# A change to a kernel

A Trainium2 kernel in Tile. Each change is traced through the code before it is run; then its result is given, and at the end why.

## The inputs

From the reference program:

~~~python
kernel_name = 'mk_gnn_preln_d1_gnn_r8_954763'
_drawn_inputs = setup_inputs
def setup_inputs(seed: int=0):
    np.random.seed(seed)
    _w = jnp.asarray
    def _rec_inputs():
        import jax
        import jax.numpy as jnp
        _gk = jax.random.key(seed)
        x = -0.000202 + 1 * jax.random.normal(jax.random.fold_in(_gk, 1), (12500, 128), jnp.float32)
        src = jax.random.randint(jax.random.fold_in(_gk, 2), (400000,), 0, 12500, jnp.int32)
        dst = jax.random.randint(jax.random.fold_in(_gk, 3), (400000,), 0, 12500, jnp.int32)
        _o = jnp.argsort(dst, stable=True)
        src = src[_o]
        dst = dst[_o]
        return (x, src, dst)
    x, src, dst = _rec_inputs()
    def _L0_gnn_setup():
        import jax, jax.numpy as jnp
        import numpy as np
        N_NODES = 6250
        N_EDGES = 100000
        DIM = 128
        BN_EPS = 1e-05
        key = jax.random.key(seed)
        ks = jax.random.split(key, 12)
        d = DIM
        s = 1.0 / np.sqrt(d)
        x = jax.random.normal(ks[0], (N_NODES, d), dtype=jnp.float32)
        edge_index = jax.random.randint(ks[1], (2, N_EDGES), 0, N_NODES, dtype=jnp.int64)
        W_msg = jax.random.uniform(ks[2], (d, d), jnp.float32, -s, s)
        b_msg = jax.random.uniform(ks[3], (d,), jnp.float32, -s, s)
        sa = 1.0 / np.sqrt(2 * d)
        W_att = jax.random.uniform(ks[4], (2 * d, 1), jnp.float32, -sa, sa)
        b_att = jax.random.uniform(ks[5], (1,), jnp.float32, -sa, sa)
        W_ih = jax.random.uniform(ks[6], (3 * d, d), jnp.float32, -s, s)
        b_ih = jax.random.uniform(ks[7], (3 * d,), jnp.float32, -s, s)
        W_hh = jax.random.uniform(ks[8], (3 * d, d), jnp.float32, -s, s)
        b_hh = jax.random.uniform(ks[9], (3 * d,), jnp.float32, -s, s)
        gamma = jnp.ones((d,), jnp.float32)
        beta = jnp.zeros((d,), jnp.float32)
        return {'x': x, 'edge_index': edge_index, 'W_msg': W_msg, 'b_msg': b_msg, 'W_att': W_att, 'b_att': b_att, 'W_ih': W_ih, 'b_ih': b_ih, 'W_hh': W_hh, 'b_hh': b_hh, 'gamma': gamma, 'beta': beta}
    _L0_gnn_all = _L0_gnn_setup()
    _L0_gnn_in = {k: v for k, v in _L0_gnn_all.items() if k in ('W_msg', 'b_msg', 'W_att', 'b_att', 'W_ih', 'b_ih', 'W_hh', 'b_hh', 'gamma', 'beta')}
    del _L0_gnn_all
    return {'x': x, 'src': src, 'dst': dst, 'L0_gnn_W_msg': _L0_gnn_in['W_msg'], 'L0_gnn_b_msg': _L0_gnn_in['b_msg'], 'L0_gnn_W_att': _L0_gnn_in['W_att'], 'L0_gnn_b_att': _L0_gnn_in['b_att'], 'L0_gnn_W_ih': _L0_gnn_in['W_ih'], 'L0_gnn_b_ih': _L0_gnn_in['b_ih'], 'L0_gnn_W_hh': _L0_gnn_in['W_hh'], 'L0_gnn_b_hh': _L0_gnn_in['b_hh'], 'L0_gnn_gamma': _L0_gnn_in['gamma'], 'L0_gnn_beta': _L0_gnn_in['beta']}
def setup_inputs(seed=0):
    import zlib
    import numpy as np
    out = dict(_drawn_inputs(seed))
    spreads = {'L0_gnn_gamma': (1.0, 0.2), 'L0_gnn_beta': (0.0, 0.1)}
    factors = {'L0_gnn_b_ih': 4.688, 'L0_gnn_b_hh': 4.889}
    for name, (base, spread) in spreads.items():
        noise = np.random.default_rng([zlib.crc32(name.encode()), seed]).standard_normal(out[name].shape)
        drawn = base * np.exp(spread * noise) if base else spread * noise
        out[name] = jnp.asarray(drawn.astype(out[name].dtype))
    for name, factor in factors.items():
        out[name] = (out[name] * factor).astype(out[name].dtype)
    return out
~~~

## The kernel

This version passes the check below.

~~~python
from contextlib import ExitStack
import concourse.bass as bass
import concourse.tile as tile
from concourse import mybir
from concourse._compat import with_exitstack
F32 = mybir.dt.float32
BF16 = mybir.dt.bfloat16
I32 = mybir.dt.int32
AF = mybir.ActivationFunctionType
OP = mybir.AluOpType
PSUM = bass.MemoryType.PSUM
DRAM = bass.MemoryType.DRAM
N = 12500
D = 128
E = 400000
P = 128
NB = -(-N // P)
NBF = N // P
REM = N - NBF * P
NCH = E // P
G = 512
NG = -(-N // G)
TW = 130
LN_EPS = 1e-5
BN_EPS = 1e-5
PER = N // NCH
XB = 44
D0 = XB * P
SL = 64
NT0 = -(-(P // PER * XB + 47) // P)
W = 96
C0 = (D0 - W // 2) // PER
T0 = C0 // P
NT = NCH // P
RT = NCH - NT * P
HH = NB // 2
NSTEP = 16
LAG = 5
K4 = 4
NC4 = -(-(NCH - C0) // K4) * K4
XAHEAD = 4
AHEAD = 8
HOT = [-13 + 7 * i // 2 for i in range(NSTEP // 2)]
CAHEAD = 2
EARLY = 80
def win0(c):
    return min(max(PER * c + 2 - W // 2, D0), N - W)
def rows(ap, offset, dims):
    return bass.AP(tensor=ap.tensor, offset=ap.offset + offset, ap=dims)
@with_exitstack
def gnn_kernel(ctx: ExitStack, tc: tile.TileContext, x, src, dst, w_msg, b_msg, w_att, b_att,
               w_ih, b_ih, w_hh, b_hh, gamma, beta, pairs, out):
    nc = tc.nc
    const = ctx.enter_context(tc.tile_pool(name="const", bufs=1))
    dram = ctx.enter_context(tc.tile_pool(name="dram", bufs=1, space=DRAM))
    table = dram.tile([N, TW], F32, name="table")
    hTd = dram.tile([P, N], F32, name="hTd")
    hnd = dram.tile([P, N], F32, name="hnd")
    lhd = dram.tile([P, XB * 2 * SL], BF16, name="lhd")
    aggd = dram.tile([N + P, D], F32, name="aggd")
    jp = const.tile([P, P], I32, name="jp")
    nc.gpsimd.iota(jp, pattern=[[1, P]], base=0, channel_multiplier=-1)
    ident = const.tile([P, P], F32, name="ident")
    nc.vector.tensor_scalar(ident, jp, 0.0, None, op0=OP.is_equal)
    iw = const.tile([P, W, 2], BF16, name="iw")
    nc.gpsimd.iota(iw, pattern=[[1, W], [0, 2]], base=0, channel_multiplier=0,
                   allow_small_or_imprecise_dtypes=True)
    ilo = const.tile([P, P, 2], BF16, name="ilo")
    nc.gpsimd.iota(ilo, pattern=[[1, P], [0, 2]], base=1, channel_multiplier=0,
                   allow_small_or_imprecise_dtypes=True)
    ihi = const.tile([P, NB, 2], BF16, name="ihi")
    nc.gpsimd.iota(ihi, pattern=[[P, NB], [0, 2]], base=0, channel_multiplier=0,
                   allow_small_or_imprecise_dtypes=True)
    wcat = const.tile([P, TW], F32, name="wcat")
    bcat = const.tile([P, TW], F32, name="bcat")
    nc.vector.memset(bcat, 0.0)
    onec = const.tile([P, 1], F32, name="onec")
    nc.vector.memset(onec, 1.0)
    epsc = const.tile([P, 1], F32, name="epsc")
    nc.vector.memset(epsc, LN_EPS)
    nc.scalar.dma_start(wcat[:, 0:D], w_msg)
    nc.scalar.dma_start(wcat[:, D:D + 1], w_att[0:D, :])
    nc.scalar.dma_start(wcat[:, D + 1:D + 2], w_att[D:2 * D, :])
    nc.scalar.dma_start(bcat[:, 0:D], rows(b_msg, 0, [[0, P], [1, D]]))
    nc.scalar.dma_start(bcat[:, D:D + 1], rows(b_att, 0, [[0, P], [1, 1]]))
    wa2 = const.tile([P, P], F32, name="wa2")
    nc.vector.tensor_copy(wa2, wcat[:, D + 1:D + 2].to_broadcast([P, P]))
    braw = const.tile([P, 6], F32, name="braw")
    gb = const.tile([P, 2], F32, name="gb")
    brz = const.tile([P, 2], F32, name="brz")
    wT = const.tile([P, 6, P], F32, name="wT")
    stats = const.tile([P, NG, 6], F32, name="stats")
    NCNT = XB // 4 + 1
    cnt = const.tile([P, NCNT], F32, name="cnt")
    okay = const.tile([1, 1], I32, name="okay")
    tab = const.tile([P, NB, TW], F32, name="tab")
    dloc = const.tile([P, NC4], BF16, name="dloc")
    sidx = const.tile([P, NCH - C0], I32, name="sidx")
    def group(g):
        return g * G, min(G, N - g * G)
    def blocks(n):
        return [(j, min(P, n - j * P)) for j in range(-(-n // P))]
    with tc.tile_pool(name="edges", bufs=1) as ep, tc.tile_pool(name="ell", bufs=4) as lp4, \
            tc.tile_pool(name="eps", bufs=2, space=PSUM) as eps, \
            tc.tile_pool(name="ln", bufs=3) as lp, \
            tc.tile_pool(name="lps", bufs=3, space=PSUM) as lps:
        smp = ep.tile([P, NT0], I32, name="smp")
        with nc.allow_non_contiguous_dma(reason="one in 128"):
            nc.sync.dma_start(smp, rows(dst, 0, [[P, P], [P * P, NT0]]))
        smf = ep.tile([P, NT0], F32, name="smf")
        nc.vector.tensor_copy(smf, smp)
        sbc = ep.tile([P, NT0 * P], F32, name="sbc")
        for t0 in range(0, NT0, 4):
            ps = eps.tile([P, 4 * P], F32, name="ps")
            n = min(4, NT0 - t0)
            for t in range(n):
                nc.tensor.matmul(ps[:, t * P:(t + 1) * P],
                                 smf[:, t0 + t:t0 + t + 1].to_broadcast([P, P]), ident,
                                 start=True, stop=True)
            nc.scalar.copy(sbc[:, t0 * P:(t0 + n) * P], ps[:, :n * P])
        pcol = ep.tile([P, XB], F32, name="pcol")
        nc.gpsimd.iota(pcol, pattern=[[P, XB]], base=0, channel_multiplier=1,
                       allow_small_or_imprecise_dtypes=True)
        ones = ep.tile([P, P], F32, name="ones")
        nc.vector.memset(ones, 1.0)
        rowf = ep.tile([P, XB], F32, name="rowf")
        rowi = ep.tile([P, XB], I32, name="rowi")
        offf = ep.tile([P, XB], F32, name="offf")
        offi = ep.tile([P, XB], I32, name="offi")
        base = ep.tile([P, XB], F32, name="base")
        nc.gpsimd.iota(base, pattern=[[P // PER, XB]], base=-16, channel_multiplier=0,
                       allow_small_or_imprecise_dtypes=True)
        nc.vector.tensor_scalar(base, base, -1.0, None, op0=OP.max)
        QS = XB // 4
        rts = {}
        def edge_rows(i):
            q = slice(i * QS, i * QS + QS)
            for b in range(q.start, q.stop):
                k0, k1 = max(32 * b - 15, 0), 32 * b + 47
                junk = lp4.tile([P, P], F32, name="junk")
                nc.vector.scalar_tensor_tensor(junk[:, :k1 - k0], sbc[:, k0:k1], pcol[:, b:b + 1],
                                               ones[:, :k1 - k0], op0=OP.is_lt, op1=OP.mult,
                                               accum_out=rowf[:, b:b + 1])
            nc.vector.tensor_add(rowf[:, q], rowf[:, q], base[:, q])
            nc.vector.tensor_scalar(rowf[:, q], rowf[:, q], 0.0, None, op0=OP.max)
            nc.vector.tensor_copy(rowi[:, q], rowf[:, q])
            for b in range(q.start, q.stop):
                rts[b] = lp4.tile([P, P], I32, name="rt", bufs=2 * QS + 2)
                nc.gpsimd.indirect_dma_start(
                    out=rts[b], out_offset=None, in_=dst.rearrange("(r c) -> r c", c=P),
                    in_offset=bass.IndirectOffsetOnAxis(ap=rowi[:, b:b + 1], axis=0))
        def offsets(i):
            q = slice(i * QS, i * QS + QS)
            for b in range(q.start, q.stop):
                junk = lp4.tile([P, P], F32, name="junk")
                nc.vector.scalar_tensor_tensor(junk, rts[b], pcol[:, b:b + 1], ones,
                                               op0=OP.is_lt, op1=OP.mult,
                                               accum_out=offf[:, b:b + 1])
            nc.vector.scalar_tensor_tensor(offf[:, q], rowf[:, q], float(P), offf[:, q],
                                           op0=OP.mult, op1=OP.add)
            nc.vector.tensor_scalar(offf[:, q], offf[:, q], float(E - SL), 2.0,
                                    op0=OP.min, op1=OP.mult)
            nc.vector.tensor_copy(offi[:, q], offf[:, q])
        stack = ep.tile([P, SL], F32, name="stack")
        nc.vector.tensor_add(stack, ident[:, 0:SL], ident[:, SL:P])
        diag = []
        for i in range(2):
            t = ep.tile([P, 4, 2, P], F32, name=f"diag{i}")
            nc.vector.memset(t, 0.0)
            diag.append(t)
        raws = {}
        def edge_slots(i):
            raws[i] = lp4.tile([P, 4, SL, 2], I32, name="raw")
            for j in range(4):
                nc.gpsimd.indirect_dma_start(
                    out=raws[i][:, j, :, :].rearrange("p s t -> p (s t)"), out_offset=None,
                    in_=pairs,
                    in_offset=bass.IndirectOffsetOnAxis(ap=offi[:, 4 * i + j:4 * i + j + 1], axis=0))
        def parts(i):
            raw, dg, b0 = raws[i], diag[i % 2], 4 * i
            hit = lp4.tile([P, 4, SL], F32, name="hit")
            nc.vector.scalar_tensor_tensor(
                hit, raw[:, :, :, 1], 0.0, pcol[:, b0:b0 + 4, None].to_broadcast([P, 4, SL]),
                op0=OP.add, op1=OP.is_equal, accum_out=cnt[:, i:i + 1])
            lo = lp4.tile([P, 4, SL], I32, name="lo")
            nc.vector.tensor_scalar(lo, raw[:, :, :, 0], P - 1, None, op0=OP.bitwise_and)
            for h in range(2):
                r = slice(h * SL, (h + 1) * SL)
                nc.vector.scalar_tensor_tensor(dg[r, :, 0, r], lo[r], 1.0, hit[r],
                                               op0=OP.add, op1=OP.mult)
                nc.vector.tensor_sub(dg[r, :, 1, r], raw[r, :, :, 0], lo[r])
            ps = eps.tile([P, 4 * P], F32, name="ps")
            for j in range(8):
                nc.tensor.matmul(ps[:, j * SL:(j + 1) * SL], dg[:, j // 2, j % 2, :], stack,
                                 start=True, stop=True)
            lh = lp4.tile([P, 4 * P], BF16, name="lhw")
            nc.scalar.copy(lh, ps)
            nc.scalar.dma_start(lhd[:, b0 * P:b0 * P + 4 * P], lh)
        nc.vector.memset(tab[:, NBF, :], 0.0)
        xts = {}
        def load_x(g):
            n0, n = group(g)
            full = n // P
            xts[g] = lp.tile([P, 4, D], F32, name="xt", bufs=XAHEAD + 2)
            nc.sync.dma_start(xts[g][:, 0:full, :],
                              x[n0:n0 + full * P, :].rearrange("(t p) d -> p t d", p=P))
            if n % P:
                nc.sync.dma_start(xts[g][:n % P, full, :], x[n0 + full * P:n0 + n, :])
        for g in range(XAHEAD):
            load_x(g)
        def table_rows(g):
            n0, n = group(g)
            bl = blocks(n)
            nb = len(bl)
            full = n // P
            if g + XAHEAD < NG:
                load_x(g + XAHEAD)
            xt = xts[g]
            mv = lp.tile([P, 4, 2], F32, name="mv")
            for j, k in bl:
                st = lp.tile([P, 6], F32, name="st")
                nc.vector.bn_stats(st[:k], xt[:k, j, :])
                nc.vector.bn_aggr(mv[:k, j, :], st[:k])
            rstd = lp.tile([P, 4, 1], F32, name="rstd")
            nmr = lp.tile([P, 4, 1], F32, name="nmr")
            for j0, j1, k in ((0, full, P), (full, nb, n % P)):
                if j0 == j1:
                    continue
                r = rstd[:k, j0:j1, :]
                nc.scalar.activation(r, mv[:k, j0:j1, 1:2], AF.Sqrt, bias=epsc[:k])
                nc.vector.reciprocal(r, r)
                nc.vector.scalar_tensor_tensor(nmr[:k, j0:j1, :], mv[:k, j0:j1, 0:1], -1.0, r,
                                               op0=OP.mult, op1=OP.mult)
            ht = lp.tile([P, 4, D], F32, name="ht")
            pt = lps.tile([P, G], F32, name="pt")
            for j, k in bl:
                nc.scalar.activation(ht[:k, j, :], xt[:k, j, :], AF.Relu,
                                     bias=nmr[:k, j, :], scale=rstd[:k, j, :])
                nc.tensor.transpose(pt[:, j * P:j * P + k], ht[:k, j, :], ident[:k, :k])
            hT = lp.tile([P, G], F32, name="hT")
            nc.scalar.copy(hT[:, :n], pt[:, :n])
            nc.sync.dma_start(hTd[:, n0:n0 + n], hT[:, :n])
            b0 = n0 // P
            for j0 in range(0, nb, 2):
                pm = lps.tile([P, 2, TW], F32, name="pm")
                for j, k in bl[j0:j0 + 2]:
                    nc.tensor.matmul(pm[:k, j - j0, :], hT[:, j * P:j * P + k], wcat,
                                     start=True, stop=True)
                ks = [k for _, k in bl[j0:j0 + 2]]
                if len(set(ks)) == 1:
                    nc.vector.tensor_add(tab[:ks[0], b0 + j0:b0 + j0 + len(ks), :],
                                         pm[:ks[0], :len(ks), :],
                                         bcat[:ks[0], None, :].to_broadcast([ks[0], len(ks), TW]))
                else:
                    for j, k in bl[j0:j0 + 2]:
                        nc.vector.tensor_add(tab[:k, b0 + j, :], pm[:k, j - j0, :], bcat[:k, :])
            nc.sync.dma_start(table[n0:n0 + full * P, :].rearrange("(t p) d -> p t d", p=P),
                              tab[:, b0:b0 + full, :])
            if n % P:
                nc.sync.dma_start(table[n0 + full * P:n0 + n, :], tab[:n % P, b0 + full, :])
        steps = [(edge_rows, 0), (edge_rows, 1), None, (offsets, 0), (edge_rows, 2), None, None,
                 (offsets, 1), (edge_rows, 3), None, None, (edge_slots, 0), (edge_slots, 1), None,
                 (offsets, 2), None, (parts, 0), (offsets, 3), (edge_slots, 2), None]
        for i in range(3, XB // 4):
            steps += [(edge_slots, i), (parts, i - 2), None] + [None] * (i % 3 == 0)
        steps += [(parts, XB // 4 - 2), (parts, XB // 4 - 1)]
        g = 0
        for s in steps:
            if s is not None:
                s[0](s[1])
            elif g < NG:
                table_rows(g)
                g += 1
        while g < NG:
            table_rows(g)
            g += 1
        w0 = ep.tile([P, NCH - C0], F32, name="w0")
        nc.gpsimd.iota(w0, pattern=[[PER, NCH - C0]], base=PER * C0 + 2 - W // 2,
                       channel_multiplier=0, allow_small_or_imprecise_dtypes=True)
        nc.vector.tensor_scalar(w0, w0, float(D0), float(N - W), op0=OP.max, op1=OP.min)
        if NC4 > NCH - C0:
            nc.vector.memset(dloc[:, NCH - C0:NC4], -1.0)
        for name, e in (("s", src), ("d", dst)):
            nt = NT - T0
            raw = ep.tile([P, nt + 1, P], I32, name="raw_e")
            nc.sync.dma_start(raw[:, 0:nt, :], rows(e, T0 * P * P, [[P, P], [P * P, nt], [1, P]]))
            nc.sync.dma_start(raw[:RT, nt, :], rows(e, NT * P * P, [[P, RT], [1, P]]))
            f = ep.tile([P, nt + 1, P], F32, name="f_e")
            nc.vector.tensor_copy(f[:, 0:nt, :], raw[:, 0:nt, :])
            nc.vector.tensor_copy(f[:RT, nt, :], raw[:RT, nt, :])
            for t0 in range(0, nt + 1, 4):
                ps = eps.tile([P, 4 * P], F32, name="ps")
                n = 0
                for t in range(t0, min(t0 + 4, nt + 1)):
                    k = P if t < nt else RT
                    nc.tensor.transpose(ps[:, n:n + k], f[:k, t, :], ident[:k, :k])
                    n += k
                c = (T0 + t0) * P - C0
                o = max(0, -c)
                cs = slice(c + o, c + n)
                if name == "s":
                    nc.vector.tensor_copy(sidx[:, cs], ps[:, o:n])
                else:
                    nc.vector.tensor_sub(dloc[:, cs], ps[:, o:n], w0[:, cs])
        ge = ep.tile([P, NCH - C0], F32, name="ge")
        dl = dloc[:, 0:NCH - C0]
        nc.vector.tensor_scalar(ge, dl, 0.0, None, op0=OP.is_ge)
        nc.vector.scalar_tensor_tensor(w0, dl, float(W), ge, op0=OP.is_lt, op1=OP.mult,
                                       accum_out=cnt[:, NCNT - 1:NCNT])
        tot = ep.tile([P, 1], F32, name="tot")
        nc.vector.tensor_reduce(tot, cnt, axis=mybir.AxisListType.X, op=OP.add)
        pc = eps.tile([P, 4 * P], F32, name="ps")
        nc.tensor.matmul(pc[0:1, 0:1], tot, onec, start=True, stop=True)
        nc.vector.tensor_copy(okay, pc[0:1, 0:1])
        wraw = ep.tile([P, 6, D], F32, name="wraw")
        nc.scalar.dma_start(wraw[:, 0:3, :], w_ih.rearrange("(g p) d -> p g d", p=P))
        nc.scalar.dma_start(wraw[:, 3:6, :], w_hh.rearrange("(g p) d -> p g d", p=P))
        with nc.allow_non_contiguous_dma(reason="a few vectors"):
            nc.scalar.dma_start(braw[:, 0:3], b_ih.rearrange("(g p) -> p g", p=P))
            nc.scalar.dma_start(braw[:, 3:6], b_hh.rearrange("(g p) -> p g", p=P))
            nc.scalar.dma_start(gb[:, 0:1], rows(gamma, 0, [[1, P], [1, 1]]))
            nc.scalar.dma_start(gb[:, 1:2], rows(beta, 0, [[1, P], [1, 1]]))
        nc.vector.tensor_add(brz, braw[:, 0:2], braw[:, 3:5])
        for i in range(6):
            t = eps.tile([P, 4 * P], F32, name="ps")
            nc.tensor.transpose(t[:, :P], wraw[:, i, :], ident)
            nc.vector.tensor_copy(wT[:, i, :], t[:, :P])
    def gru_steps(pool, psum, tag, g, agg, keep=None):
        n0, n = group(g)
        h = pool.tile([P, G], F32, name="gh")[:, :n]
        nc.sync.dma_start(h, hTd[:, n0:n0 + n])
        def gate(wi, wh):
            ps = psum.tile([P, G], F32, name="gp", tag=tag)[:, :n]
            if wh is not None:
                nc.tensor.matmul(ps, wT[:, wh, :], h, start=True, stop=wi is None)
            if wi is not None:
                nc.tensor.matmul(ps, wT[:, wi, :], agg, start=wh is None, stop=True)
            return ps
        r = pool.tile([P, G], F32, name="r")[:, :n]
        z = pool.tile([P, G], F32, name="z")[:, :n]
        nc.scalar.activation(r, gate(0, 3), AF.Sigmoid, bias=brz[:, 0:1])
        yield
        nc.vector.scalar_tensor_tensor(r, gate(None, 5), braw[:, 5:6], r, op0=OP.add, op1=OP.mult)
        yield
        nc.vector.tensor_add(r, gate(2, None), r)
        nc.scalar.activation(r, r, AF.Tanh, bias=braw[:, 2:3])
        yield
        nc.scalar.activation(z, gate(1, 4), AF.Sigmoid, bias=brz[:, 1:2])
        yield
        nc.vector.tensor_sub(h, h, r)
        nc.vector.tensor_mul(h, h, z)
        hn = h if keep is None else keep[:, n0:n0 + n]
        nc.vector.tensor_add(hn, h, r)
        nc.vector.bn_stats(stats[:, g, :], hn)
        if keep is None:
            nc.sync.dma_start(hnd[:, n0:n0 + n], hn)
    def gru(*args):
        for _ in gru_steps(*args):
            pass
    def load_rows(t, g):
        n0, n = group(g)
        full = n // P
        nc.sync.dma_start(t[:, 0:full, :],
                          x[n0:n0 + full * P, :].rearrange("(t p) d -> p t d", p=P))
        if n % P:
            nc.sync.dma_start(t[:n % P, full, :], x[n0 + full * P:n0 + n, :])
    def affine(pool):
        mv = pool.tile([P, 2], F32, name="bmv", bufs=1)
        nc.vector.bn_aggr(mv, stats)
        a = pool.tile([P, 2], F32, name="ba", bufs=1)
        nc.vector.tensor_scalar(a[:, 0:1], mv[:, 1:2], BN_EPS, None, op0=OP.add)
        nc.scalar.activation(a[:, 0:1], a[:, 0:1], AF.Sqrt)
        nc.vector.reciprocal(a[:, 0:1], a[:, 0:1])
        nc.vector.tensor_mul(a[:, 0:1], a[:, 0:1], gb[:, 0:1])
        nc.vector.tensor_mul(a[:, 1:2], mv[:, 0:1], a[:, 0:1])
        nc.vector.tensor_sub(a[:, 1:2], gb[:, 1:2], a[:, 1:2])
        return a
    def finish(psum, g, a, y, xr):
        n0, n = group(g)
        full = n // P
        if g % 3 == 2:
            nc.vector.tensor_scalar(y, y, a[:, 0:1], a[:, 1:2], op0=OP.mult, op1=OP.add)
        else:
            nc.scalar.activation(y, y, AF.Identity, bias=a[:, 1:2], scale=a[:, 0:1])
        pt = psum.tile([P, 4, P], F32, name="py")
        for j, k in blocks(n):
            nc.tensor.transpose(pt[:k, j, :], y[:, j * P:j * P + k], ident)
        nc.vector.tensor_add(xr[:, 0:full, :], pt[:, 0:full, :], xr[:, 0:full, :])
        eng = nc.sync if g % 2 else nc.scalar
        eng.dma_start(out[n0:n0 + full * P, :].rearrange("(t p) d -> p t d", p=P), xr[:, 0:full, :])
        if n % P:
            k = n % P
            nc.vector.tensor_add(xr[:k, full, :], pt[:k, full, :], xr[:k, full, :])
            eng.dma_start(out[n0 + full * P:n0 + n, :], xr[:k, full, :])
    with tc.tile_pool(name="main", bufs=1) as mp, tc.tile_pool(name="gath", bufs=16) as gp, \
            tc.tile_pool(name="gps", bufs=2, space=PSUM) as gps, \
            tc.tile_pool(name="aps", bufs=1, space=PSUM) as aps:
        def counted(hp, op, cps, mps):
            bufs = [hp.tile([P, HH, P], F32, name=f"att{i}") for i in range(3)]
            a2 = acc = agg = lh = None
            hot = {}
            cnts = {}
            nxt = (0, 0)
            off = NSTEP + LAG
            for s in range(2 * XB * NSTEP + 2 * off):
                k, t = divmod(s, NSTEP)
                b, h = divmod(k, 2)
                if b < XB:
                    if (b % 4, h, t) == (0, 0, 0):
                        hb = mp.tile([P, G], F32, name="hb")
                        nc.sync.dma_start(hb, hTd[:, b * P:b * P + G])
                        a2 = mps.tile([P, G], F32, name="a2d")
                        nc.tensor.matmul(a2, wa2, hb, start=True, stop=True)
                    o = b % 4 * P
                    for i in range(HH * t // NSTEP, HH * (t + 1) // NSTEP):
                        j = h * HH + i
                        nc.scalar.activation(bufs[k % 3][:, i, :], a2[:, o:o + P], AF.Sigmoid,
                                             bias=tab[:, j, D:D + 1])
                while nxt[0] < XB and off - CAHEAD + nxt[0] * 2 * NSTEP + HOT[nxt[1]] <= s:
                    b, i = nxt
                    if (b % 4, i) == (0, 0):
                        lh = mp.tile([P, 4, 2, SL], BF16, name="lh", bufs=2)
                        nc.sync.dma_start(lh, lhd[:, b * P:b * P + 4 * P])
                    ol = op.tile([P, 4, P, 2], BF16, name="ol")
                    oh = op.tile([P, 4, NB, 2], BF16, name="oh")
                    for o, io, j, n in ((ol, ilo, 0, P), (oh, ihi, 1, NB)):
                        nc.vector.tensor_tensor(
                            o, io[:, None, :, :].to_broadcast([P, 4, n, 2]),
                            lh[:, b % 4, j, 8 * i:8 * i + 8].rearrange("p (a o f) -> p a o f", a=4, o=1)
                            .to_broadcast([P, 4, n, 2]), op=OP.is_equal)
                    hot[b, i] = ol, oh
                    nxt = (b, i + 1) if i < NSTEP // 2 - 1 else (b + 1, 0)
                k, t = divmod(s - off + CAHEAD, NSTEP)
                b, h = divmod(k, 2)
                if 0 <= b < XB:
                    e, i = t % 2, t // 2
                    ol, oh = hot[b, i]
                    r = slice(e * SL, e * SL + SL)
                    c = cps.tile([P, 8, HH], F32, name="c", tag="ring")
                    for j in range(8):
                        u, f = divmod(j, 2)
                        nc.tensor.matmul(c[:, j, :], ol[r, u, :, f],
                                         oh[r, u, h * HH:(h + 1) * HH, f], start=True, stop=True)
                    cnts[k, t] = c
                k, t = divmod(s - off, NSTEP)
                if (k, t) in cnts:
                    c = cnts.pop((k, t))
                    d0 = t % 2 * SL + t // 2 * 8
                    av = bufs[k % 3][:, :, d0:d0 + 8]
                    nc.vector.tensor_mul(av, c.rearrange("p f s -> p s f"), av)
                k, t = divmod(s - 2 * off, NSTEP)
                b, h = divmod(k, 2)
                if b >= 0:
                    if (h, t) == (0, 0):
                        acc = mps.tile([P, P], F32, name="dacc")
                    n = NSTEP - 2 if h == 0 else NSTEP
                    u = t - NSTEP + n
                    for i in range(max(HH * u // n, 0), max(HH * (u + 1) // n, 0)):
                        j = h * HH + i
                        nc.tensor.matmul(acc, tab[:, j, 0:D], bufs[k % 3][:, i, :],
                                         start=j == 0, stop=j == NB - 1)
                    if (h, t) == (1, NSTEP - 1):
                        o = b % 4 * P
                        if o == 0:
                            agg = mp.tile([P, G], F32, name="aggc")
                        nc.vector.tensor_copy(agg[:, o:o + P], acc)
                        if o + P == G:
                            todo.append(gru_steps(mp, cps, "ring", b // 4, agg))
                yield
        fin = {}
        todo = []
        gts = {}
        def gather(c):
            gts[c] = gp.tile([P, TW], F32, name="gt")
            nc.gpsimd.indirect_dma_start(
                out=gts[c], out_offset=None, in_=table,
                in_offset=bass.IndirectOffsetOnAxis(ap=sidx[:, c - C0:c - C0 + 1], axis=0))
        def gathered(cps):
            for c in range(C0, C0 + AHEAD):
                gather(c)
            last = {}
            for c in range(C0, NCH):
                for g in range(win0(c) // G, (win0(c) + W - 1) // G + 1):
                    last[g] = c
            acc = {}
            a2, s = None, -G
            for c0 in range(C0, NCH, K4):
                cs = range(c0, min(c0 + K4, NCH))
                oh = gp.tile([P, K4 // 2, W, 2], BF16, name="oh4", bufs=2)
                nc.vector.tensor_tensor(
                    oh, iw[:, None, :, :].to_broadcast([P, K4 // 2, W, 2]),
                    dloc[:, c0 - C0:c0 - C0 + K4].rearrange("p (a o f) -> p a o f", a=K4 // 2, o=1)
                    .to_broadcast([P, K4 // 2, W, 2]), op=OP.is_equal)
                sg = gp.tile([P, K4, W], F32, name="sg", bufs=3)
                for c in cs:
                    if c + AHEAD < NCH:
                        gather(c + AHEAD)
                    v = win0(c)
                    if v + W > s + G:
                        s = v
                        n = min(G, N - s)
                        hw = mp.tile([P, G], F32, name="hw")
                        nc.sync.dma_start(hw[:, :n], hTd[:, s:s + n])
                        a2 = aps.tile([P, G], F32, name="a2g")
                        nc.tensor.matmul(a2[:, :n], wa2, hw[:, :n], start=True, stop=True)
                    nc.scalar.activation(sg[:, c - c0, :], a2[:, v - s:v - s + W], AF.Sigmoid,
                                         bias=gts[c][:, D:D + 1])
                    if c == cs[-1]:
                        m = len(cs)
                        if m == K4:
                            nc.vector.tensor_mul(
                                sg.rearrange("p (a f) w -> p a f w", f=2),
                                oh.rearrange("p a w f -> p a f w"),
                                sg.rearrange("p (a f) w -> p a f w", f=2))
                        else:
                            for i in range(m):
                                nc.vector.tensor_mul(sg[:, i, :], oh[:, i // 2, :, i % 2], sg[:, i, :])
                    yield
                for c in cs:
                    gt = gts.pop(c)
                    v = win0(c)
                    g0, g1 = v // G, (v + W - 1) // G
                    for g in range(g0, g1 + 1):
                        lo, hi = max(v, g * G), min(v + W, g * G + G)
                        first = g not in acc
                        if first:
                            acc[g] = gps.tile([P, G], F32, name="acc")
                        nc.tensor.matmul(acc[g][:, lo - g * G:hi - g * G], gt[:, 0:D],
                                         sg[:, c - c0, lo - v:hi - v], start=first,
                                         stop=last[g] == c, skip_group_check=True)
                    for g in (g0, g1) if g1 > g0 else (g0,):
                        if last[g] == c:
                            n = group(g)[1]
                            ag = mp.tile([P, G], F32, name="agg")
                            nc.vector.tensor_copy(ag[:, :n], acc[g][:, :n])
                            if fin:
                                todo.append(gru_steps(mp, fin["ps"], "gp", g, ag[:, :n], fin["hn"]))
                            else:
                                todo.append(gru_steps(mp, cps, "ring", g, ag[:, :n]))
                                fin_from[0] = g + 1
        def work():
            if todo and next(todo[0], todo) is todo:
                todo.pop(0)
        fin_from = [XB // 4]
        with tc.tile_pool(name="half", bufs=1) as hp, tc.tile_pool(name="hot", bufs=9) as op, \
                tc.tile_pool(name="cps", bufs=3, space=PSUM) as cps, \
                tc.tile_pool(name="mps", bufs=1, space=PSUM) as mps:
            na = 2 * XB * NSTEP + 2 * (NSTEP + LAG)
            nb = NCH - C0 - EARLY
            cn, gs = counted(hp, op, cps, mps), gathered(cps)
            done = 0
            for i in range(nb):
                next(gs)
                work()
                while done < na * (i + 1) // nb:
                    next(cn)
                    done += 1
            while todo:
                work()
        with tc.tile_pool(name="fin", bufs=1) as fp, tc.tile_pool(name="fps", bufs=2, space=PSUM) as fps:
            fin["hn"] = fp.tile([P, N], F32, name="hn")
            fin["ps"] = fps
            xs = fp.tile([P, NB, D], F32, name="xs")
            for g in range(fin_from[0]):
                n0, n = group(g)
                nc.sync.dma_start(fin["hn"][:, n0:n0 + n], hnd[:, n0:n0 + n])
            for g in range(NG):
                load_rows(xs[:, 4 * g:min(4 * g + 4, NB), :], g)
            for _ in gs:
                work()
            while todo:
                work()
            a = affine(fp)
            for g in range(NG):
                n0, n = group(g)
                finish(fps, g, a, fin["hn"][:, n0:n0 + n], xs[:, 4 * g:min(4 * g + 4, NB), :])
    rv = nc.values_load(okay[0:1, 0:1], min_val=0, max_val=E)
    with tc.If(rv < E):
        with tc.tile_pool(name="sl", bufs=2) as sp, \
                tc.tile_pool(name="slp", bufs=1, space=PSUM) as sps:
            zero = sp.tile([P, D], F32, name="zero", bufs=1)
            nc.vector.memset(zero, 0.0)
            for r0 in range(0, N + P, P):
                k = min(P, N + P - r0)
                nc.sync.dma_start(aggd[r0:r0 + k, :], zero[:k])
            before = sp.tile([P, P], F32, name="before", bufs=1)
            nc.vector.tensor_scalar(before, jp, 0.0, None, op0=OP.is_lt)
            dump = sp.tile([P, 1], F32, name="dump", bufs=1)
            nc.gpsimd.iota(dump, pattern=[[0, 1]], base=N, channel_multiplier=1,
                           allow_small_or_imprecise_dtypes=True)
            with tc.For_i(0, E, P) as e0:
                si = sp.tile([P, 1], I32, name="si")
                di = sp.tile([P, 1], I32, name="di")
                with nc.allow_non_contiguous_dma(reason="one index per partition"):
                    nc.sync.dma_start(si, src[bass.ds(e0, P)].rearrange("(p o) -> p o", o=1))
                    nc.sync.dma_start(di, dst[bass.ds(e0, P)].rearrange("(p o) -> p o", o=1))
                gs = sp.tile([P, TW], F32, name="gs")
                gd = sp.tile([P, TW], F32, name="gd")
                ga = sp.tile([P, D], F32, name="ga")
                for t, tab, i in ((gs, table, si), (gd, table, di), (ga, aggd, di)):
                    nc.gpsimd.indirect_dma_start(
                        out=t, out_offset=None, in_=tab,
                        in_offset=bass.IndirectOffsetOnAxis(ap=i[:, 0:1], axis=0))
                att = sp.tile([P, 1], F32, name="att")
                nc.scalar.activation(att, gs[:, D:D + 1], AF.Sigmoid, bias=gd[:, D + 1:D + 2])
                nc.vector.tensor_scalar(gs[:, 0:D], gs[:, 0:D], att, None, op0=OP.mult)
                df = sp.tile([P, 1], F32, name="df")
                nc.vector.tensor_copy(df, di)
                db = sp.tile([P, P], F32, name="db")
                nc.vector.tensor_copy(db, df.to_broadcast([P, P]))
                pd = sps.tile([P, P], F32, name="pd")
                nc.tensor.transpose(pd, db, ident)
                eq = sp.tile([P, P], F32, name="eq")
                nc.vector.tensor_scalar(eq, pd, df, None, op0=OP.is_equal)
                pm = sps.tile([P, D], F32, name="pms")
                nc.tensor.matmul(pm, eq, gs[:, 0:D], start=True, stop=True)
                nc.vector.tensor_add(ga, pm, ga)
                nf = sp.tile([P, 1], F32, name="nf")
                nc.vector.scalar_tensor_tensor(db, eq, 1.0, before, op0=OP.mult, op1=OP.mult,
                                               accum_out=nf)
                dd = sp.tile([P, 1], F32, name="ddi")
                nc.vector.tensor_scalar(nf, nf, 1.0, None, op0=OP.min)
                nc.vector.tensor_sub(dd, dump, df)
                nc.vector.tensor_mul(dd, dd, nf)
                wi = sp.tile([P, 1], I32, name="wi")
                nc.vector.tensor_add(wi, dd, df)
                nc.gpsimd.indirect_dma_start(
                    out=aggd, out_offset=bass.IndirectOffsetOnAxis(ap=wi[:, 0:1], axis=0),
                    in_=ga, in_offset=None)
        with tc.tile_pool(name="sg", bufs=2) as sp, \
                tc.tile_pool(name="sgp", bufs=1, space=PSUM) as sps:
            for g in range(NG):
                n0, n = group(g)
                at = sp.tile([P, 4, D], F32, name="at")
                pt = sps.tile([P, G], F32, name="ptr")
                for j, k in blocks(n):
                    nc.sync.dma_start(at[:k, j, :], aggd[n0 + j * P:n0 + j * P + k, :])
                    nc.tensor.transpose(pt[:, j * P:j * P + k], at[:k, j, :], ident[:k, :k])
                agg = sp.tile([P, G], F32, name="agg2")
                nc.vector.tensor_copy(agg[:, :n], pt[:, :n])
                gru(sp, sps, "gp", g, agg[:, :n])
            a = affine(sp)
            for g in range(NG):
                n0, n = group(g)
                y = sp.tile([P, G], F32, name="y")
                nc.sync.dma_start(y[:, :n], hnd[:, n0:n0 + n])
                xr = sp.tile([P, 4, D], F32, name="xr")
                load_rows(xr, g)
                finish(sps, g, a, y[:, :n], xr)
_INS = ["x", "src", "dst", "L0_gnn_W_msg", "L0_gnn_b_msg", "L0_gnn_W_att", "L0_gnn_b_att", "L0_gnn_W_ih",
        "L0_gnn_b_ih", "L0_gnn_W_hh", "L0_gnn_b_hh", "L0_gnn_gamma", "L0_gnn_beta"]
def kernel(**inputs):
    import numpy as _np
    import concourse.bacc as _bacc
    import concourse.tile as _tile
    from concourse.bass_utils import run_bass_kernel_spmd as _run
    nc = _bacc.Bacc("TRN2", target_bir_lowering=False, num_devices=1)
    arrays, args = {}, []
    for name in _INS:
        a = _np.ascontiguousarray(inputs[name])
        arrays[f"in_{name}"] = a
        args.append(nc.dram_tensor(f"in_{name}", a.shape, mybir.dt.from_np(a.dtype), kind="ExternalInput").ap())
    pairs = _np.ascontiguousarray(_np.stack([inputs["src"], inputs["dst"]], axis=-1).reshape(-1, 1))
    arrays["in_pairs"] = pairs
    args.append(nc.dram_tensor("in_pairs", pairs.shape, mybir.dt.from_np(pairs.dtype), kind="ExternalInput").ap())
    args.append(nc.dram_tensor("out_0", (N, D), F32, kind="ExternalOutput").ap())
    with _tile.TileContext(nc) as tc:
        gnn_kernel(tc, *args)
    r = _run(nc, [arrays], core_ids=[0])
    return r.results[0]["out_0"]
~~~

## The check

Each version is built for the chip and then run in the instruction-level simulator with its race detector on. The run must end, and the outputs must be finite and agree with the reference within bounds. A version can fail by a data race, a semaphore race, a deadlock, NaN or inf, wrong values, a read of memory that it has not written, or a refusal by the build. The simulator fills memory that was never written with NaN and refuses most reads of bytes that still belong to an earlier tile. Tile gives a tile its slot at its first write; tiles of one tag take their slots in the order in which the code first writes them, while other ready work may be reordered; a deadlock over slots is found when the kernel is built.

## Change 1, to the kernel above

~~~diff
--- before.py
+++ after.py
@@ -28,20 +28,22 @@
 D0 = XB * P
 SL = 64
 NT0 = -(-(P // PER * XB + 47) // P)
+GW = G - 96
+NS = XB // 4 + -(-(N - D0) // GW)
 W = 96
 C0 = (D0 - W // 2) // PER
 T0 = C0 // P
 NT = NCH // P
 RT = NCH - NT * P
 HH = NB // 2
-NSTEP = 16
-LAG = 5
+NSTEP = 8
+LAG = 2
 K4 = 4
 NC4 = -(-(NCH - C0) // K4) * K4
 XAHEAD = 4
 AHEAD = 8
-HOT = [-13 + 7 * i // 2 for i in range(NSTEP // 2)]
-CAHEAD = 2
+HOT = [(-13 + 7 * i // 2) // 2 for i in range(NSTEP)]
+CAHEAD = 1
 EARLY = 80
 def win0(c):
     return min(max(PER * c + 2 - W // 2, D0), N - W)
@@ -89,7 +91,7 @@
     gb = const.tile([P, 2], F32, name="gb")
     brz = const.tile([P, 2], F32, name="brz")
     wT = const.tile([P, 6, P], F32, name="wT")
-    stats = const.tile([P, NG, 6], F32, name="stats")
+    stats = const.tile([P, NS, 6], F32, name="stats")
     NCNT = XB // 4 + 1
     cnt = const.tile([P, NCNT], F32, name="cnt")
     okay = const.tile([1, 1], I32, name="okay")
@@ -98,6 +100,11 @@
     sidx = const.tile([P, NCH - C0], I32, name="sidx")
     def group(g):
         return g * G, min(G, N - g * G)
+    def span(g):
+        if g < XB // 4:
+            return group(g)
+        n0 = D0 + (g - XB // 4) * GW
+        return n0, min(GW, N - n0)
     def blocks(n):
         return [(j, min(P, n - j * P)) for j in range(-(-n // P))]
     with tc.tile_pool(name="edges", bufs=1) as ep, tc.tile_pool(name="ell", bufs=4) as lp4, \
@@ -326,7 +333,7 @@
             nc.tensor.transpose(t[:, :P], wraw[:, i, :], ident)
             nc.vector.tensor_copy(wT[:, i, :], t[:, :P])
     def gru_steps(pool, psum, tag, g, agg, keep=None):
-        n0, n = group(g)
+        n0, n = span(g)
         h = pool.tile([P, G], F32, name="gh")[:, :n]
         nc.sync.dma_start(h, hTd[:, n0:n0 + n])
         def gate(wi, wh):
@@ -393,7 +400,7 @@
             nc.vector.tensor_add(xr[:k, full, :], pt[:k, full, :], xr[:k, full, :])
             eng.dma_start(out[n0 + full * P:n0 + n, :], xr[:k, full, :])
     with tc.tile_pool(name="main", bufs=1) as mp, tc.tile_pool(name="gath", bufs=16) as gp, \
-            tc.tile_pool(name="gps", bufs=2, space=PSUM) as gps, \
+            tc.tile_pool(name="gps", bufs=1, space=PSUM) as gps, \
             tc.tile_pool(name="aps", bufs=1, space=PSUM) as aps:
         def counted(hp, op, cps, mps):
             bufs = [hp.tile([P, HH, P], F32, name=f"att{i}") for i in range(3)]
@@ -429,31 +436,32 @@
                             lh[:, b % 4, j, 8 * i:8 * i + 8].rearrange("p (a o f) -> p a o f", a=4, o=1)
                             .to_broadcast([P, 4, n, 2]), op=OP.is_equal)
                     hot[b, i] = ol, oh
-                    nxt = (b, i + 1) if i < NSTEP // 2 - 1 else (b + 1, 0)
+                    nxt = (b, i + 1) if i < NSTEP - 1 else (b + 1, 0)
                 k, t = divmod(s - off + CAHEAD, NSTEP)
                 b, h = divmod(k, 2)
                 if 0 <= b < XB:
-                    e, i = t % 2, t // 2
-                    ol, oh = hot[b, i]
-                    r = slice(e * SL, e * SL + SL)
-                    c = cps.tile([P, 8, HH], F32, name="c", tag="ring")
-                    for j in range(8):
-                        u, f = divmod(j, 2)
-                        nc.tensor.matmul(c[:, j, :], ol[r, u, :, f],
-                                         oh[r, u, h * HH:(h + 1) * HH, f], start=True, stop=True)
-                    cnts[k, t] = c
+                    ol, oh = hot[b, t]
+                    for e in range(2):
+                        r = slice(e * SL, e * SL + SL)
+                        c = cps.tile([P, 8, HH], F32, name="c", tag="ring")
+                        for j in range(8):
+                            u, f = divmod(j, 2)
+                            nc.tensor.matmul(c[:, j, :], ol[r, u, :, f],
+                                             oh[r, u, h * HH:(h + 1) * HH, f], start=True, stop=True)
+                        cnts[k, t, e] = c
                 k, t = divmod(s - off, NSTEP)
-                if (k, t) in cnts:
-                    c = cnts.pop((k, t))
-                    d0 = t % 2 * SL + t // 2 * 8
-                    av = bufs[k % 3][:, :, d0:d0 + 8]
-                    nc.vector.tensor_mul(av, c.rearrange("p f s -> p s f"), av)
+                for e in range(2):
+                    if (k, t, e) in cnts:
+                        c = cnts.pop((k, t, e))
+                        d0 = e * SL + t * 8
+                        av = bufs[k % 3][:, :, d0:d0 + 8]
+                        nc.vector.tensor_mul(av, c.rearrange("p f s -> p s f"), av)
                 k, t = divmod(s - 2 * off, NSTEP)
                 b, h = divmod(k, 2)
                 if b >= 0:
                     if (h, t) == (0, 0):
                         acc = mps.tile([P, P], F32, name="dacc")
-                    n = NSTEP - 2 if h == 0 else NSTEP
+                    n = NSTEP - 1 if h == 0 else NSTEP
                     u = t - NSTEP + n
                     for i in range(max(HH * u // n, 0), max(HH * (u + 1) // n, 0)):
                         j = h * HH + i
@@ -478,11 +486,8 @@
         def gathered(cps):
             for c in range(C0, C0 + AHEAD):
                 gather(c)
-            last = {}
-            for c in range(C0, NCH):
-                for g in range(win0(c) // G, (win0(c) + W - 1) // G + 1):
-                    last[g] = c
-            acc = {}
+            home = {c: min((win0(c) - D0) // GW, NS - XB // 4 - 1) for c in range(C0, NCH)}
+            acc = before = None
             a2, s = None, -G
             for c0 in range(C0, NCH, K4):
                 cs = range(c0, min(c0 + K4, NCH))
@@ -519,31 +524,33 @@
                 for c in cs:
                     gt = gts.pop(c)
                     v = win0(c)
-                    g0, g1 = v // G, (v + W - 1) // G
-                    for g in range(g0, g1 + 1):
-                        lo, hi = max(v, g * G), min(v + W, g * G + G)
-                        first = g not in acc
-                        if first:
-                            acc[g] = gps.tile([P, G], F32, name="acc")
-                        nc.tensor.matmul(acc[g][:, lo - g * G:hi - g * G], gt[:, 0:D],
-                                         sg[:, c - c0, lo - v:hi - v], start=first,
-                                         stop=last[g] == c, skip_group_check=True)
-                    for g in (g0, g1) if g1 > g0 else (g0,):
-                        if last[g] == c:
-                            n = group(g)[1]
-                            ag = mp.tile([P, G], F32, name="agg")
-                            nc.vector.tensor_copy(ag[:, :n], acc[g][:, :n])
-                            if fin:
-                                todo.append(gru_steps(mp, fin["ps"], "gp", g, ag[:, :n], fin["hn"]))
-                            else:
-                                todo.append(gru_steps(mp, cps, "ring", g, ag[:, :n]))
-                                fin_from[0] = g + 1
+                    g = home[c]
+                    o = v - D0 - g * GW
+                    first, end = g != home.get(c - 1), g != home.get(c + 1)
+                    if first:
+                        acc = gps.tile([P, G], F32, name="acc")
+                    nc.tensor.matmul(acc[:, o:o + W], gt[:, 0:D], sg[:, c - c0, :],
+                                     start=first, stop=end, skip_group_check=True)
+                    if end:
+                        m = o + W
+                        ag = mp.tile([P, G], F32, name="agg", bufs=2)
+                        nc.vector.tensor_copy(ag[:, :m], acc[:, :m])
+                        if before is not None:
+                            nc.vector.tensor_add(ag[:, :G - GW], ag[:, :G - GW], before[:, GW:])
+                        before = ag
+                        g += XB // 4
+                        n = span(g)[1]
+                        if fin:
+                            todo.append(gru_steps(mp, fin["ps"], "gp", g, ag[:, :n], fin["hn"]))
+                        else:
+                            todo.append(gru_steps(mp, cps, "ring", g, ag[:, :n]))
+                            fin_from[0] = g + 1
         def work():
             if todo and next(todo[0], todo) is todo:
                 todo.pop(0)
         fin_from = [XB // 4]
         with tc.tile_pool(name="half", bufs=1) as hp, tc.tile_pool(name="hot", bufs=9) as op, \
-                tc.tile_pool(name="cps", bufs=3, space=PSUM) as cps, \
+                tc.tile_pool(name="cps", bufs=4, space=PSUM) as cps, \
                 tc.tile_pool(name="mps", bufs=1, space=PSUM) as mps:
             na = 2 * XB * NSTEP + 2 * (NSTEP + LAG)
             nb = NCH - C0 - EARLY
@@ -562,7 +569,7 @@
             fin["ps"] = fps
             xs = fp.tile([P, NB, D], F32, name="xs")
             for g in range(fin_from[0]):
-                n0, n = group(g)
+                n0, n = span(g)
                 nc.sync.dma_start(fin["hn"][:, n0:n0 + n], hnd[:, n0:n0 + n])
             for g in range(NG):
                 load_rows(xs[:, 4 * g:min(4 * g + 4, NB), :], g)
@@ -629,8 +636,8 @@
                     in_=ga, in_offset=None)
         with tc.tile_pool(name="sg", bufs=2) as sp, \
                 tc.tile_pool(name="sgp", bufs=1, space=PSUM) as sps:
-            for g in range(NG):
-                n0, n = group(g)
+            for g in range(NS):
+                n0, n = span(g)
                 at = sp.tile([P, 4, D], F32, name="at")
                 pt = sps.tile([P, G], F32, name="ptr")
                 for j, k in blocks(n):
~~~

### Trace

1. The hunks, in order.
 - Constants: adds `GW`=416 and `NS`; `NSTEP` 16→8, `LAG` 5→2, a new `HOT`, `CAHEAD` 2→1.
 - `stats` grows from NG to NS entries, and `span(g)` is new.
 - `gru_steps` uses `span`.
 - The PSUM pool `gps` goes from 2 slots to 1.
 - `counted`: two ring tiles per step, keyed (k,t,e), and a different accumulation pace.
 - `gathered`: `home[c]` gives each chunk one accumulator of 512 columns; `ag` has 2 slots and its overlap is added from `before`.
 - `cps` goes from 3 slots to 4; the `hn` reload and the fallback loop use `span`.

2. Constants. D0=44·128=5632 and N−D0=6868. 6868/416 rounds up to 17, so NS=11+17=28. `span(27)` is n0=5632+16·416=12288, n=212, ending at 12500. C0=(5632−48)//4=1396 and NCH=3125, which leaves 1729 chunks. The spans tile 0..12500 without gap, and `counted` supplies g=0..10 while `gathered` supplies 11..27, so all 28 entries of `stats` get a writer. Closed.

3. PSUM banks. In the main phase: gps 1, aps 1, cps 4, mps 2 (`a2d`, `dacc`), 8 in all. In the last phase: 1+1+2·2 (`gp`, `py`)=6. The ring tile is 8·49·4=1568 bytes, inside one 2 KiB bank. It fits.

4. SBUF, since `agg` grows by 2048 bytes. With 32-byte padding: small constants 7936, `tab` 50976, `dloc` 3488, `sidx` 6944, `gt` 8704, `oh4` 1536, `sg` 4608, `att` 75264, hot 9·3616=32544, main 18432. The total is 210432 against about 208 KiB (the usable figure in the Trainium skill's SBUF page). That leaves about 2,400 bytes. The final phase swaps 107808 bytes for 100176 plus small tiles. Closed.

5. Does `counted` read hot tiles before they exist, or reuse them too soon? `HOT` is −7,−5,−3,−2,0,2,4,5. Tile (b,i) is created at 9+16b+HOT[i] and used at 9+16b+i and 9+16b+8+i; HOT[i]≤i throughout, and creation precedes use within a step. Nine slots: (b+1,i+1) lands at 16+HOT[i+1], relative to 9+16b; for i=0 that is 11>8, for i=3 it is 16>11, for i=6 it is 21>14. For i=7, (b+2,0) arrives at 25>15. Slice `8*i:8*i+8` reaches 64=SL at i=7. Closed.

6. Are the three `att` buffers overwritten early? Buffer k is filled at steps 8k..8k+7, multiplied at 8k+10..8k+17, and read by matmuls at 8k+20..8k+27. Buffer k+3 starts at 8k+24. At 8k+24 the sigmoids write slices 0..5; for h=1, t=0..3 have already read 0..23, and for h=0 (n=7, u=t−1) 0..20. At 8k+27 the writes cover 18..23, while by the prior step h=1 has read up to 41. The last h=0 trip reaches HH·7//7=49. Order is preserved.

7. Can the ring with 4 slots lock? At a step, two tiles for the next step are written while two are still awaiting `tensor_mul`: 4 live. A `gru_steps` gate adds one, consumed by its own activation or vector operation, which needs no later ring tile. The multiplies of the older pair likewise depend only on earlier matmuls and sigmoids. No cycle appears. The keys (k,t,e) and `d0 = e * SL + t * 8` cover all 128 columns. `na`=724 equals the loop's 2·44·8+20 trips.

8. Now `gathered`: which columns of `acc` does each home write? win0(c)=max(4c−46,5632), capped at 12404. For c=1396..1419 the offset is 0. For c=1420 win0=5634, offset 2; from then on win0−D0=4c−5678, which is always 2 modulo 4. Since 416 is a multiple of 4, o stays 2 modulo 4 in every later home, apart from the cap. Home 0 ends with c=1523: 4·1523−5678=414, so o=414 and the last columns are 414..509. Its m is 510. Bounds hold: 510≤512.

9. Home 1 begins at c=1524: 6096−5678=418, home 418//416=1, o=2. The line `nc.tensor.matmul(acc[:, o:o + W], gt[:, 0:D], sg[:, c - c0, :],` with start=True writes columns 2..97. Later chunks write from 6, 10 and up to 414..509. Who writes columns 0 and 1 of this tile? No memset of `acc` stands before it, and every matmul in home 1 has o≥2. So nobody.

10. Who reads them? At `end`, `nc.vector.tensor_copy(ag[:, :m], acc[:, :m])` with m=510 reads columns 0..509. Columns 0 and 1 are in the read. With `bufs=1` in `gps`, the new `acc` takes the slot of home 0's tile, whose chunks at o=0 wrote those columns. The Trainium skill's PSUM page says `first_mm` clears bits, not data, over the bank; the bytes therefore remain home 0's sums. That is a read of bytes still belonging to an earlier tile.

11. Could the old code have had the same hole? There `lo, hi = max(v, g * G), min(v + W, g * G + G)` split a straddling window in two, so the next group's first matmul began at its column 0. The hole is new.

12. A second read of the same kind: `nc.vector.tensor_add(ag[:, :G - GW], ag[:, :G - GW], before[:, GW:])` reads columns 416..511 of home 0's `ag`, while the copy wrote only 0..509. Columns 510 and 511 are never written in that tile. It follows the copy of step 10 on the vector engine, so it is met later, and both come from the offset being 2 modulo 4 while `GW` is a multiple of 4.

13. The remaining places. Home 16 ends at win0=12404, o=116, m=212=n, in range. For the other homes n=416≤510. The fallback uses `blocks(416)`, with a last block of 32 rows. `ag` with two slots: `before` is last read at the next home's end, about 104 chunks later, and a slot is released only after its readers. These raise nothing.

14. Weighing. The unwritten columns 0..1 of `acc`, read at the end of home 1, depend only on arithmetic and happen on every schedule, in the main path before any output. A simulator that refuses stale bytes should stop there. If that read were let through, the nodes at D0+416 and D0+417 would receive home 0's sums added in, and `before[:, 510:512]` would follow as an unwritten read. The forecast is a refused read of bytes not written in this tile.

Verdict before the run: it reads memory that it has not written, or goes out of bounds (chance of passing: 4 in 100).

### Result

The version read memory that it had not written, or went out of bounds.

~~~text
RuntimeError: Attempt to read data for psum tensor acc_4701 (id: 211) accessed memory that's potentially conflicting with
  - acc_2134 (line 531, id: 106)
~~~

## Trying a fix

Steps 9, 10 and 12 found it: `acc_4701` is most likely home 1's tile, `acc_2134` home 0's, whose bytes sit in columns 0 and 1. A repair can bound the copy by the first `o`, and the overlap by the previous home's `m - GW`, with untouched columns taken from `before`.

~~~diff
--- before.py
+++ after.py
@@ -530,4 +530,5 @@
                     if first:
                         acc = gps.tile([P, G], F32, name="acc")
+                        lo = o
                     nc.tensor.matmul(acc[:, o:o + W], gt[:, 0:D], sg[:, c - c0, :],
                                      start=first, stop=end, skip_group_check=True)
@@ -535,8 +536,10 @@
                         m = o + W
                         ag = mp.tile([P, G], F32, name="agg", bufs=2)
-                        nc.vector.tensor_copy(ag[:, :m], acc[:, :m])
+                        nc.vector.tensor_copy(ag[:, lo:m], acc[:, lo:m])
                         if before is not None:
-                            nc.vector.tensor_add(ag[:, :G - GW], ag[:, :G - GW], before[:, GW:])
-                        before = ag
+                            nc.vector.tensor_copy(ag[:, :lo], before[:, GW:GW + lo])
+                            nc.vector.tensor_add(ag[:, lo:tail], ag[:, lo:tail],
+                                                 before[:, GW + lo:GW + tail])
+                        before, tail = ag, m - GW
                         g += XB // 4
                         n = span(g)[1]
~~~

For homes 1 to 15 the copy reads columns 2..509, all written by that home's matmuls. Columns 0 and 1 come from 416 and 417 of `before`, columns 2..93 get the sum, and 510 and 511 are never read. Home 0 has `lo` 0 and home 16 still fills 212 columns. No tile or slot is added. The remaining risk is a fault in the hot ring, the four-slot ring or the last phase that the early stop hid. Chance of passing: 88 in 100.

The patched version passed the check.

The passing run confirms that the bounded copy and carry-over read only written bytes and that the results agree; the patched version was not run on a chip. It cures the fault and keeps `GW`, the single `gps` slot and the overlap add. It gives up only one short extra vector copy in each of homes 1 to 16. The code shows no other place to mend.

## Why change 1 failed

The deciding rule, refusal of bytes that still belong to an earlier tile, comes from the stated check and the message. Before the change, `lo, hi = max(v, g * G), min(v + W, g * G + G)` made every later group start at its column 0.

A chip would be harmed (not run): the Trainium skill's PSUM page says `first_mm` clears bits, not data, so old sums would be added to the wrong nodes.

The trace in hindsight. The forecast was right. Steps 8 to 10 decided it, and they hold.

Step 12 is false in "both come from the offset being 2 modulo 4". With offsets 0 modulo 4 and `GW`=416, the last o is 412 and m is 508, so `before[:, GW:]` would still read unwritten columns 508..511. Its cause is that o stays below `GW`, so m stays below `GW` + `W` = 512, while the add reads up to column 511. The patched version ends that read at `tail`.

Step 4 is false in "100176 plus small tiles": with its own 32-byte padding, `hn` takes 50016 and `xs` 50176, together 100192.

The failing run settles the refused read; it did not reach the unwritten `before` columns.

To carry over. When windows of a fixed stride are reassigned whole to accumulators, compute the first and last offset of a later accumulator, and check that each copy and carry-over reads only columns its own matmuls or copies wrote.
